# A change to a kernel

A Trainium2 kernel in raw Bass. Each change is traced through the code before it is run; then its result is given, and at the end why.

## The inputs

From the reference program:

~~~python
kernel_name = 'mk_prb_d1_jaxref_r8_7ed714'
~~~

The reference program's inputs, by name, type and shape:

~~~text
L0_attn_x: float32 [4, 512, 128]
L0_attn_nm_w1: float32 [128, 128]
L0_attn_nm_b1: float32 [128]
L0_attn_nm_w2: float32 [128, 128]
L0_attn_nm_b2: float32 [128]
L0_attn_q_w: float32 [128, 128]
L0_attn_q_b: float32 [128]
L0_attn_k_w: float32 [128, 128]
L0_attn_k_b: float32 [128]
L0_attn_v_w: float32 [128, 128]
L0_attn_v_b: float32 [128]
L0_ffn_gamma: float32 [128]
L0_ffn_beta: float32 [128]
L0_ffn_Wr: float32 [128, 8]
L0_ffn_br: float32 [8]
L0_ffn_W1: float32 [8, 128, 512]
L0_ffn_b1: float32 [8, 512]
L0_ffn_W2: float32 [8, 512, 128]
L0_ffn_b2: float32 [8, 128]
~~~

## The kernel

This version passes the check below. Parts that the changes do not touch are left out, as marked.

~~~python
import concourse.bass as bass
from concourse import mybir
from contextlib import ExitStack
def build(nc, x, nm_w1, nm_b1, nm_w2, nm_b2, q_w, q_b, k_w, k_b, v_w, v_b,
          gamma, beta, Wr, br, W1, b1, W2, b2, out):
    f32 = mybir.dt.float32
    i32 = mybir.dt.int32
    u32 = mybir.dt.uint32
    bf16 = mybir.dt.bfloat16
    ALU = mybir.AluOpType
    ACT = mybir.ActivationFunctionType
    AX = mybir.AxisListType.X
    P = 128
    B, S, H = x.shape
    E, _, F = W1.shape
    K = 2
    N = B * S
    TB = S // P
    NT = N // P
    FC = F // P
    HALF = 32
    WIN = P + 2 * HALF
    CH = WIN - P
    PADK = (TB + 1) * P
    EPS = 1e-5
    SCALE = float(H) ** -0.5
    NEG = -1e30
    ROW = H + 2
# ... lines 29 to 34 stand in the diff
    assert H == P and TB == 4 and MAXBLK == U * IT and N * K // P >= E
    xt = x.rearrange("b (t p) h -> p (b t) h", p=P)
    ot = out.rearrange("b (t p) h -> p (b t) h", p=P)
    disp = nc.dram_tensor("disp", [E * REG + P, ROW], f32, kind="Internal").ap()
# ... lines 39 to 41 left out
    with ctx:
        def sb(name, shape, dt=f32):
            return ctx.enter_context(nc.sbuf_tensor(name, shape, dt))
        def sem(name):
            return ctx.enter_context(nc.semaphore(name))
        ident = sb("ident", [P, P])
        upper = sb("upper", [P, P], bf16)
        ones = sb("ones", [P, P], bf16)
        minus_half = sb("minus_half", [P, TB])
        identb = sb("identb", [P, P], bf16)
        band = sb("band", [P, TB, WIN], bf16)
        iota_e = sb("iota_e", [P, E])
        region = sb("region", [P, E])
        iota_j = sb("iota_j", [1, MAXBLK])
        iota_128 = sb("iota_128", [1, NT])
        one_row = sb("one_row", [1, E])
# ... lines 58 to 66 stand in the diff
        NROWS = E * FC + E + 6
# ... lines 68 to 73 stand in the diff
        x_sb = sb("x_sb", [P, NT, H])
        xn = sb("xn", [P, NT, H])
        stats = sb("stats", [P, 2, NT, 6])
        mv = sb("mv", [P, 2, NT, 2])
# ... lines 78 to 81 left out
        zrow = sb("zrow", [P, NT, K, ROW])
# ... lines 83 to 91 left out
        oh = sb("oh", [P, NT, K, E])
        mask = sb("mask", [P, NT, E], bf16)
        msum = sb("msum", [P, B, E], bf16)
        before = sb("before", [P, B + 1, E], bf16)
# ... lines 96 to 103 stand in the diff
        incl = sb("incl", [1, E])
        past = sb("past", [1, MAXBLK, E])
        pastn = sb("pastn", [1, MAXBLK, E])
        eb = sb("eb", [1, MAXBLK])
        excl = sb("excl", [1, MAXBLK])
        jrel = sb("jrel", [1, MAXBLK])
        startf = sb("startf", [1, MAXBLK])
        start_i = sb("start_i", [1, MAXBLK], i32)
# ... lines 112 to 119 stand in the diff
        nmax = sb("nmax", [P, 2, TB])
        prob = sb("prob", [P, 2, TB, WIN])
        psums = sb("psums", [P, 2, TB])
# ... lines 123 to 129 stand in the diff
        c_tot = sb("c_tot", [H, 1])
# ... lines 131 to 136 stand in the diff
        xgT = sb("xgT", [H, U, P])
        w1c = sb("w1c", [H, U, F + FC])
        hT = sb("hT", [P, U, FC, P])
        ys = sb("ys", [P, U, H])
        yk = sb("yk", [P, K, NT, H])
        bank = [ctx.enter_context(nc.psum_tensor(f"bank{i}", [P, 512], f32)) for i in range(8)]
# ... lines 143 to 145 left out
        s_ps = [bank[i][:, :].rearrange("p (t c) -> p t c", t=2) for i in (0, 1)]
        pTa_ps, pTb_ps = tiles(2), tiles(3)
        logit_ps = bank[4][:, 0:NT * E].rearrange("p (t e) -> p t e", e=E)
        rank_ps = bank[4][:, NT * E:2 * NT * E].rearrange("p (t e) -> p t e", e=E)
        small_ps = bank[7]
        total_ps = bank[4][:, 2 * NT * E:2 * NT * E + E]
# ... lines 152 to 158 stand in the diff
        y_ps = tiles(7)
        x_in = [sem(f"x_in{b}") for b in range(B)]
        rows_in = sem("rows_in")
        w1_in = sem("w1_in")
        w2_in = sem("w2_in")
# ... lines 164 to 169 stand in the diff
        pads_out = sem("pads_out")
        sent = sem("sent")
        xg_in = [sem(f"xg_in{s}") for s in range(U)]
        y_out = [sem(f"y_out{s}") for s in range(U)]
        yk_in = [sem(f"yk_in{b}") for b in range(B)]
        stored = sem("stored")
# ... lines 176 to 201 stand in the diff
            for e in range(E):
                n = sp.value_load(count_i[0:1, e:e + 1], min_val=0, max_val=N)
                sp.dma_start(disp[bass.ds(n + e * REG, P), :], padrow[:, :]).then_inc(pads_out, 16)
            sp.wait_ge(pads_out, 16 * (E + 1))
            sp.wait_ge(sent, 16 * NT * K)
            def load_block(j, s):
                r = sp.value_load(start_i[0:1, bass.ds(j, 1)], min_val=0, max_val=E * REG)
                sp.dma_start(xg[:, s, :], disp[bass.ds(r, P), :]).then_inc(xg_in[s], 16)
            for s in range(U):
                load_block(s, s)
            with sp.Fori(1, IT) as it:
                for s in range(U):
                    sp.wait_ge(xgT_t, U * it - U + s + 1)
                    sp.wait_ge(meta_ok, U * it - U + s + 1)
                    load_block(U * it + s, s)
            for s in range(U):
                sp.wait_ge(y_out[s], 16 * IT)
            for b in range(0, B, 2):
                sp.dma_start(yk[:, 0, TB * b:TB * b + TB, :], yt[:, 0, TB * b:TB * b + TB, :]).then_inc(yk_in[b], 16)
                sp.dma_start(yk[:, 1, TB * b:TB * b + TB, :], yt[:, 1, TB * b:TB * b + TB, :]).then_inc(yk_in[b], 16)
            for b in range(B):
                sp.wait_ge(out_ok, b + 1)
                sp.dma_start(ot[:, TB * b:TB * b + TB, :], acc[:, TB * b:TB * b + TB, :]).then_inc(stored, 16)
            sp.wait_ge(stored, 16 * B)
        @block.gpsimd
# ... lines 227 to 264 stand in the diff
                                minus_half[:, :], ALU.pow).then_inc(done, 1)
                if l == 1:
                    pool.wait_ge(done, b + 1)
                    g.tensor_tensor(nmr[:, TB * b:TB * b + TB], negmean[:, TB * b:TB * b + TB],
                                    rstd[:, 1, TB * b:TB * b + TB], ALU.mult).then_inc(nmr_ok, 1)
            def send(b, k):
# ... lines 271 to 279 stand in the diff
                pool.wait_ge(pos_ok, b + 1)
                pool.wait_ge(gate_ok, b + 1)
                send(b, 0)
# ... lines 283 to 309 stand in the diff
            def norm1_stats(b):
                dve.wait_ge(x_in[b], 16)
                for t in range(TB * b, TB * b + TB):
                    last = v_.bn_stats(stats[:, 0, t, :], x_sb[:, t, :])
# ... lines 314 to 319 left out
                v_.tensor_scalar(veps[:, 0, TB * b:TB * b + TB], mv[:, 0, TB * b:TB * b + TB, 1], EPS, None,
                                 ALU.add).then_inc(var1, 1)
            def norm1_apply(b):
                dve.wait_ge(rstd1, b + 1)
# ... lines 324 to 337 left out
                v_.tensor_scalar(veps[:, 1, TB * b:TB * b + TB], mv[:, 1, TB * b:TB * b + TB, 1], EPS, None,
                                 ALU.add).then_inc(var2, 1)
            def choose(b):
                ts = slice(TB * b, TB * b + TB)
                dve.wait_ge(logit_t, b + 1)
                v_.tensor_tensor(lg[:, ts, :], logit_ps[:, ts, :], br_bc[:, :].unsqueeze(1).to_broadcast([P, TB, E]),
                                 ALU.add).then_inc(lg_ok, 1)
# ... lines 345 to 349 left out
                v_.tensor_tensor(rel[:, ts, :], best[:, ts, :], best[:, ts, 0:1].to_broadcast([P, TB, E]),
                                 ALU.subtract).then_inc(rel_ok, 1)
# ... lines 352 to 355 left out
                v_.tensor_copy(bidxf[:, ts, :], bidx[:, ts, 0:K]).then_inc(idxf_ok, 1)
# ... lines 357 to 362 left out
                v_.tensor_tensor(mask[:, ts, :], oh[:, ts, 0, :], oh[:, ts, 1, :], ALU.add).then_inc(mask_ok, 1)
                dve.wait_ge(mask_ok, b + 1)
                with nc.allow_low_precision("counts up to 16 are exact in bfloat16"):
                    v_.tensor_reduce(msum[:, b, :], mask[:, ts, :].rearrange("p t e -> p e t"), AX,
                                     ALU.add).then_inc(msum_ok, 1)
                dve.wait_ge(msum_ok, b + 1)
                v_.tensor_tensor(before[:, b + 1, :], before[:, b, :], msum[:, b, :], ALU.add).then_inc(before_ok, 1)
            def weights(b):
                ts = slice(TB * b, TB * b + TB)
                dve.wait_ge(erel_ok, b + 1)
                v_.tensor_reduce(esum[:, ts], erel[:, ts, :], AX, ALU.add).then_inc(esum_ok, 1)
                dve.wait_ge(esum_ok, b + 1)
                v_.reciprocal(einv[:, ts], esum[:, ts]).then_inc(einv_ok, 1)
                dve.wait_ge(einv_ok, b + 1)
                v_.tensor_tensor(zrow[:, ts, :, GATE], erel[:, ts, 0:K],
                                 einv[:, ts].unsqueeze(2).to_broadcast([P, TB, K]), ALU.mult).then_inc(gate_ok, 1)
            def place(b):
                ts = slice(TB * b, TB * b + TB)
                dve.wait_ge(rank_t, b + 1)
                v_.tensor_tensor(slot[:, ts, :], rank_ps[:, ts, :], region[:, :].unsqueeze(1).to_broadcast([P, TB, E]),
                                 ALU.add).then_inc(slot_ok, 1)
                dve.wait_ge(slot_ok, b + 1)
                v_.tensor_tensor(ohslot[:, ts, :, :], oh[:, ts, :, :],
                                 slot[:, ts, :].unsqueeze(2).to_broadcast([P, TB, K, E]), ALU.mult).then_inc(ohslot_ok, 1)
                dve.wait_ge(ohslot_ok, b + 1)
                with nc.allow_low_precision("whole numbers below 2 ** 24, summed in float32"):
# ... lines 389 to 408 stand in the diff
                norm1_stats(b)
                norm1_apply(b)
            dve.wait_ge(consts, 1)
            dve.wait_ge(br_in, 16)
            for b in range(B):
                choose(b)
                if b + 2 < B:
                    norm1_stats(b + 2)
                weights(b)
# ... lines 418 to 424 stand in the diff
                ins.then_inc(table, 1)
                dve.wait_ge(table, steps[0])
# ... lines 427 to 436 left out
            v_.tensor_reduce(eb[:, :], past[:, :, :], AX, ALU.add)
            after(v_.tensor_reduce(excl[:, :], pastn[:, :, :], AX, ALU.add))
            v_.tensor_scalar(expert_i[:, :], eb[:, :], float(E - 1), None, ALU.min)
            after(v_.tensor_tensor(jrel[:, :], iota_j[:, :], excl[:, :], ALU.subtract))
# ... lines 441 to 480 stand in the diff
            def relu_half(j, s):
                dve.wait_ge(h_t1, j + 1)
                dve.wait_ge(w1c_ok, j + 1)
                for c in range(FC // 2, FC):
# ... lines 485 to 490 stand in the diff
                if it is not None:
                    dve.wait_ge(y_out[s], 16 * it)
                v_.tensor_scalar(ys[:, s, :], y_ps[:, s, :], meta_g[:, s:s + 1], None, ALU.mult).then_inc(y_ok, 1)
            dve.wait_ge(W1_in, 16)
# ... lines 495 to 500 stand in the diff
                    take_w1(j + 2, (s + 2) % U)
# ... lines 502 to 507 stand in the diff
                for s in range(U):
# ... lines 509 to 541 stand in the diff
            def normed(b):
                act.wait_ge(nmr_ok, b + 1)
                act.wait_ge(xn_ok, b + 1)
                for t in range(TB * b, TB * b + TB):
                    last = a_.activation(zrow[:, t, :, 0:H], xn[:, t, :].unsqueeze(1).to_broadcast([P, K, H]),
                                         ACT.Identity, bias=nmr[:, t:t + 1], scale=rstd[:, 1, t:t + 1])
# ... lines 548 to 571 stand in the diff
                    xn_turned(b + 1)
                    normed(b + 1)
                    hidden(b + 1)
                act.wait_ge(v_t, b + 1)
                a_.activation(v[:, b, 0:TB, :], pv_ps, ACT.Copy)
                a_.activation(v[:, b, TB, :], gd_ps[:, 0, :], ACT.Copy).then_inc(v_ok, 1)
            act.wait_ge(W1_in, 16)
            a_.activation(W1x[:, :, F:F + FC], cols[:, 0:E * FC].rearrange("p (e c) -> p e c", c=FC),
                          ACT.Copy).then_inc(w1b_ok, 1)
            def exps(b):
                for h in range(2):
                    act.wait_ge(nmax_ok, 2 * b + h + 1)
                    for i in (2 * h, 2 * h + 1):
                        last = a_.activation(prob[:, b % 2, i, :], s_ps[h][:, i % 2, 0:WIN], ACT.Exp,
                                             bias=nmax[:, b % 2, i:i + 1], accum_out=psums[:, b % 2, i:i + 1])
# ... lines 587 to 598 stand in the diff
                              bias=cols[:, BE:BE + 1], scale=cols[:, GA:GA + 1]).then_inc(xgT_ok, 1)
            def relu_half(j, s):
# ... lines 601 to 619 left out
            for b in range(1, B, 2):
                act.dma_start(yk[:, 0, TB * b:TB * b + TB, :], yt[:, 0, TB * b:TB * b + TB, :]).then_inc(yk_in[b], 16)
                act.dma_start(yk[:, 1, TB * b:TB * b + TB, :], yt[:, 1, TB * b:TB * b + TB, :]).then_inc(yk_in[b], 16)
        @block.tensor
        def _(pe):
            t_ = nc.tensor
# ... lines 626 to 630 left out
            def hidden(b):
                pe.wait_ge(xnT_ok, b + 1)
                if b >= 1:
                    pe.wait_ge(k_ok, b)
                t_.matmul(bank[2][:, :], w1_sb[:, :], xnT[:, b % 2, :], start=True, stop=True).then_inc(h1_t, 1)
            pe.wait_ge(ident_ok, 1)
# ... lines 637 to 645 stand in the diff
            for b in range(B):
                pe.wait_ge(z_ok, b + 1)
                for i in range(TB):
# ... lines 649 to 657 stand in the diff
                for i in range(TB):
# ... lines 659 to 669 stand in the diff
                r = rank_ps[:, TB * b:TB * b + TB, :]
                t_.matmul(r, upper[:, :], mask[:, TB * b:TB * b + TB, :], start=True, stop=False, skip_group_check=True)
# ... lines 672 to 677 left out
                t_.matmul(r, ones[:, :], before[:, b:b + 1, :].to_broadcast([P, TB, E]),
                          start=False, stop=True, skip_group_check=True).then_inc(rank_t, 1)
                if b + 1 < B:
# ... lines 681 to 699 stand in the diff
            def scores(b):
                pe.wait_ge(q_ok, b + 1)
                for h in range(2):
# ... lines 703 to 708 left out
                    last.then_inc(s_t, 1)
            scores(0)
            pe.wait_ge(v_ok, B)
# ... lines 712 to 727 stand in the diff
                    pe.wait_ge(pTb_ok, b)
                for i in range(TB):
# ... lines 730 to 749 stand in the diff
                    pe.wait_ge(xgT_ok, j)
                t_.transpose(xgT_ps[:, s, :], xg[:, s, 0:H], ident[:, :]).then_inc(xgT_t, 1)
# ... lines 752 to 762 left out
            def second(j, s, e):
                pe.wait_ge(h_act_ok, j + 1)
                pe.wait_ge(h_dve_ok, j + 1)
# ... lines 766 to 780 stand in the diff
                if ahead2:
                    turn_block(j + 2, (s + 2) % U, 16 * it + 16 * ((s + 2) // U) + 16)
# ... lines 783 to 811 left out
~~~

## The check

Each version is built for the chip and then run in the instruction-level simulator with its race detector on. The run must end, and the outputs must be finite and agree with the reference within bounds. A version can fail by a data race, a semaphore race, a deadlock, NaN or inf, wrong values, a read of memory that it has not written, or a refusal by the build. The simulator fills memory that was never written with NaN and refuses most reads of bytes that still belong to an earlier tile.

## Change 1, to the kernel above

~~~diff
--- before.py
+++ after.py
@@ -29,6 +29,8 @@
     GATE, DEST = H, H + 1
     REG = N + P
     MAXBLK = (N * K - E) // P + E
+    POOL_SUMS = (2, 3)
+    CB = B - 2
     NOWHERE = 1 << 20
     U = 3
     IT = MAXBLK // U
@@ -58,9 +60,9 @@
         padrow = sb("padrow", [P, ROW])
         w1_sb = sb("w1_sb", [H, H])
         w2_sb = sb("w2_sb", [H, H])
-        wq_sb = sb("wq_sb", [H, H])
-        wk_sb = sb("wk_sb", [H, H])
-        wv_sb = sb("wv_sb", [H, H])
+        wkqv = sb("wkqv", [H, 3, H])
+        w2T = sb("w2T", [H, H])
+        fold = sb("fold", [H, 3, H])
         wr_sb = sb("wr_sb", [H, E])
         br_bc = sb("br_bc", [P, E])
         vb_bc = sb("vb_bc", [P, H])
@@ -68,6 +70,7 @@
         B2, NB1, NB2, QB, KB, GA, BE = E * FC, E * FC + E, NROWS - 5, NROWS - 4, NROWS - 3, NROWS - 2, NROWS - 1
         rows = sb("rows", [NROWS, H])
         cols = sb("cols", [P, NROWS])
+        kqb = sb("kqb", [P, 2])
         qbs = sb("qbs", [P, 1])
         W1x = sb("W1x", [H, E, F + FC])
         W2s = sb("W2s", [P, E, FC, H])
@@ -96,8 +99,6 @@
         slot = sb("slot", [P, NT, E])
         ohslot = sb("ohslot", [P, NT, K, E])
         pos = sb("pos", [P, NT, K], i32)
-        ohg = sb("ohg", [P, NT, K, E])
-        gfull = sb("gfull", [P, NT, E])
         over = sb("over", [1, E, NT])
         nblk = sb("nblk", [1, E])
         count_i = sb("count_i", [1, E], i32)
@@ -112,8 +113,7 @@
         expert_i = sb("expert_i", [1, MAXBLK], i32)
         xnT = sb("xnT", [H, 2, S])
         xn2T = sb("xn2T", [H, 2, S])
-        h1T = sb("h1T", [H, S])
-        mT = sb("mT", [H, 2, PADK])
+        h1T = sb("h1T", [H, 2, PADK])
         qT = sb("qT", [H, B, S])
         kT = sb("kT", [H, B, PADK])
         v = sb("v", [P, B, TB + 1, H])
@@ -123,7 +123,6 @@
         pinv = sb("pinv", [P, 2, TB])
         pTa = sb("pTa", [P, TB, P])
         pTb = sb("pTb", [CH, TB, P])
-        gT = sb("gT", [E, TB, P])
         acc = sb("acc", [P, NT, H])
         rb1 = sb("rb1", [P, E * FC])
         c_e = sb("c_e", [H, E])
@@ -131,6 +130,9 @@
         bc = sb("bc", [H, E])
         dT = sb("dT", [H, E])
         d_rows = sb("d_rows", [E, H])
+        d_rest = sb("d_rest", [E, 2, H])
+        d_part = sb("d_part", [E, 3, H], bf16)
+        d_terms = sb("d_terms", [3, E, H], bf16)
         xg = sb("xg", [P, U, ROW])
         meta_g = sb("meta_g", [P, U])
         meta_d = sb("meta_d", [P, MAXBLK], i32)
@@ -152,7 +154,10 @@
         cols_ps = small_ps[:, 0:NROWS]
         c_ps = small_ps[:, 136:136 + E]
         d_ps = small_ps[0:E, 256:256 + H]
-        gT_ps = bank[4][0:E, :].rearrange("p (t c) -> p t c", t=TB)
+        w2T_ps = bank[5][:, 0:H]
+        vb_ps = bank[7][:, 256:256 + H]
+        kqb_ps = bank[6][:, 0:2]
+        fold_ps = bank[3][:, 0:3 * H].rearrange("p (a c) -> p a c", a=3)
         pv_ps, gd_ps = tiles(5), tiles(6)
         h_ps = [[bank[i][:, 0:F // 2].rearrange("p (c t) -> p c t", t=P) for i in pair] for pair in ((0, 1), (2, 4), (5, 6))]
         xgT_ps = tiles(3)
@@ -164,6 +169,7 @@
         wr_in = sem("wr_in")
         br_in = sem("br_in")
         wa_in = sem("wa_in")
+        dt_in = sem("dt_in")
         vb_in = sem("vb_in")
         W1_in = sem("W1_in")
         W2_in = sem("W2_in")
@@ -176,26 +182,32 @@
         (consts, ident_ok, cols_t, cols_ok, stat1, var1, rstd1, xn_ok, stat2, var2, rstd2, nmr_ok, z_ok,
          xT_t, zT_t, xnT_ok, xn2T_ok, logit_t, lg_ok, best_ok, rel_ok, erel_ok, esum_ok, einv_ok, gate_ok,
          idx_ok, idxf_ok, oh_ok, mask_ok, msum_ok, before_ok, rank_t, slot_ok, ohslot_ok, pos_ok,
-         ohg_ok, gfull_ok, h1_t, h1_ok, m_t, m_ok, k_t, k_ok, q_t, q_ok, v_t, v_ok,
+         w2T_t, w2T_ok, fold_t, fold_ok, kqb_t, kqb_ok, vb_ok, h1_t, h1_ok, k_t, k_ok, q_t, q_ok, v_t, v_ok,
          total_t, table, table_ok, s_t, nmax_ok, prob_ok, pT_t, pTa_ok, pTb_ok, pinv_ok,
-         pv_t, attn_ok, gT_t, gT_ok, gd_t, acc_ok, base_ok, c_t, cstep, d_ready, dT_t, d_ok,
+         pv_t, xsum_ok, acc_ok, c_t, cstep, d_ready, dT_t, split, d_ok,
          xgT_t, xgT_ok, meta_ok, w1b_ok, w1c_ok, h_t0, h_t1, h_act_ok, h_dve_ok, y_t, y_ok, sum_ok, out_ok,
-         const_step, free_zero) = [sem(n) for n in (
+         const_step, free_zero, psum_ok) = [sem(n) for n in (
              "consts ident_ok cols_t cols_ok stat1 var1 rstd1 xn_ok stat2 var2 rstd2 nmr_ok z_ok "
              "xT_t zT_t xnT_ok xn2T_ok logit_t lg_ok best_ok rel_ok erel_ok esum_ok einv_ok gate_ok "
              "idx_ok idxf_ok oh_ok mask_ok msum_ok before_ok rank_t slot_ok ohslot_ok pos_ok "
-             "ohg_ok gfull_ok h1_t h1_ok m_t m_ok k_t k_ok q_t q_ok v_t v_ok "
+             "w2T_t w2T_ok fold_t fold_ok kqb_t kqb_ok vb_ok h1_t h1_ok k_t k_ok q_t q_ok v_t v_ok "
              "total_t table table_ok s_t nmax_ok prob_ok pT_t pTa_ok pTb_ok pinv_ok "
-             "pv_t attn_ok gT_t gT_ok gd_t acc_ok base_ok c_t cstep d_ready dT_t d_ok "
+             "pv_t xsum_ok acc_ok c_t cstep d_ready dT_t split d_ok "
              "xgT_t xgT_ok meta_ok w1b_ok w1c_ok h_t0 h_t1 h_act_ok h_dve_ok y_t y_ok sum_ok out_ok "
-             "const_step free_zero").split()]
+             "const_step free_zero psum_ok").split()]
         block = ctx.enter_context(nc.Block())
         @block.sync
         def _(sp):
-            for b in range(B):
+            def load_x(b):
                 sp.dma_start(x_sb[:, TB * b:TB * b + TB, :], xt[:, TB * b:TB * b + TB, :]).then_inc(x_in[b], 16)
-            sp.dma_start(rows[0:B2, :], b1.rearrange("e (c p) -> (e c) p", p=P)).then_inc(rows_in, 16)
-            sp.dma_start(rows[B2:B2 + E, :], b2).then_inc(rows_in, 16)
+            load_x(0)
+            sp.dma_start(w1_sb[:, :], nm_w1).then_inc(w1_in, 16)
+            load_x(1)
+            sp.dma_start(w2_sb[:, :], nm_w2).then_inc(w2_in, 16)
+            load_x(2)
+            for i, w in enumerate((k_w, q_w, v_w)):
+                sp.dma_start(wkqv[:, i, :], w).then_inc(wa_in, 16)
+            load_x(3)
             sp.wait_ge(consts, 1)
             sp.dma_start(disp[E * REG:E * REG + P, :], padrow[:, :]).then_inc(pads_out, 16)
             sp.wait_ge(table_ok, 1)
@@ -227,38 +239,40 @@
         def _(pool):
             g = nc.gpsimd
             g.memset(ident[:, :], 0.0)
-            g.memset(identb[:, :], 0.0)
-            g.memset(upper[:, :], 0.0)
-            g.memset(minus_half[:, :], -0.5)
-            g.memset(band[:, :, :], 0.0)
-            g.memset(padrow[:, :], 0.0).then_inc(const_step, 1)
+            g.memset(minus_half[:, :], -0.5).then_inc(const_step, 1)
             pool.wait_ge(const_step, 1)
             g.affine_select(out=ident[:, :], in_=ident[:, :], compare_op=ALU.not_equal, fill=1.0,
                             base=0, pattern=[[-1, P]], channel_multiplier=1).then_inc(ident_ok, 1)
-            g.affine_select(out=identb[:, :], in_=identb[:, :], compare_op=ALU.not_equal, fill=1.0,
-                            base=0, pattern=[[-1, P]], channel_multiplier=1)
-            g.memset(padrow[:, DEST:DEST + 1], float(NOWHERE))
-            g.affine_select(out=upper[:, :], in_=upper[:, :], compare_op=ALU.is_ge, fill=1.0,
-                            base=0, pattern=[[-1, P]], channel_multiplier=1)
-            g.affine_select(out=band[:, :, :], in_=band[:, :, :], compare_op=ALU.is_ge, fill=NEG,
-                            base=0, pattern=[[0, TB], [1, WIN]], channel_multiplier=-1).then_inc(const_step, 1)
-            pool.wait_ge(const_step, 2)
-            g.affine_select(out=band[:, :, :], in_=band[:, :, :], compare_op=ALU.is_ge, fill=NEG,
-                            base=2 * HALF, pattern=[[0, TB], [-1, WIN]], channel_multiplier=1).then_inc(const_step, 1)
-            pool.wait_ge(const_step, 3)
-            g.memset(band[:, 0, 0:HALF], NEG)
-            g.memset(band[:, TB - 1, HALF + P:WIN], NEG)
-            g.iota(iota_e[:, :], pattern=[[1, E]], base=0, channel_multiplier=0,
-                   allow_small_or_imprecise_dtypes=True)
-            g.iota(region[:, :], pattern=[[REG, E]], base=0, channel_multiplier=0,
-                   allow_small_or_imprecise_dtypes=True)
-            g.iota(iota_j[:, :], pattern=[[1, MAXBLK]], base=0, channel_multiplier=0,
-                   allow_small_or_imprecise_dtypes=True)
-            g.iota(iota_128[:, :], pattern=[[P, NT]], base=0, channel_multiplier=0,
-                   allow_small_or_imprecise_dtypes=True)
-            g.iota(zrow[:, :, :, DEST:DEST + 1].rearrange("p t k o -> p t (k o)"),
-                   pattern=[[P, NT], [N, K]], base=0, channel_multiplier=1,
-                   allow_small_or_imprecise_dtypes=True).then_inc(consts, 1)
+            def constants():
+                g.memset(identb[:, :], 0.0)
+                g.memset(upper[:, :], 0.0)
+                g.memset(band[:, :, :], 0.0)
+                g.memset(padrow[:, :], 0.0).then_inc(const_step, 1)
+                pool.wait_ge(const_step, 2)
+                g.affine_select(out=identb[:, :], in_=identb[:, :], compare_op=ALU.not_equal, fill=1.0,
+                                base=0, pattern=[[-1, P]], channel_multiplier=1)
+                g.memset(padrow[:, DEST:DEST + 1], float(NOWHERE))
+                g.affine_select(out=upper[:, :], in_=upper[:, :], compare_op=ALU.is_ge, fill=1.0,
+                                base=0, pattern=[[-1, P]], channel_multiplier=1)
+                g.affine_select(out=band[:, :, :], in_=band[:, :, :], compare_op=ALU.is_ge, fill=NEG,
+                                base=0, pattern=[[0, TB], [1, WIN]], channel_multiplier=-1).then_inc(const_step, 1)
+                g.iota(iota_e[:, :], pattern=[[1, E]], base=0, channel_multiplier=0,
+                       allow_small_or_imprecise_dtypes=True)
+                g.iota(region[:, :], pattern=[[REG, E]], base=0, channel_multiplier=0,
+                       allow_small_or_imprecise_dtypes=True)
+                g.iota(iota_j[:, :], pattern=[[1, MAXBLK]], base=0, channel_multiplier=0,
+                       allow_small_or_imprecise_dtypes=True)
+                g.iota(iota_128[:, :], pattern=[[P, NT]], base=0, channel_multiplier=0,
+                       allow_small_or_imprecise_dtypes=True)
+                g.iota(zrow[:, :, :, DEST:DEST + 1].rearrange("p t k o -> p t (k o)"),
+                       pattern=[[P, NT], [N, K]], base=0, channel_multiplier=1,
+                       allow_small_or_imprecise_dtypes=True)
+                pool.wait_ge(const_step, 3)
+                g.affine_select(out=band[:, :, :], in_=band[:, :, :], compare_op=ALU.is_ge, fill=NEG,
+                                base=2 * HALF, pattern=[[0, TB], [-1, WIN]], channel_multiplier=1).then_inc(const_step, 1)
+                pool.wait_ge(const_step, 4)
+                g.memset(band[:, 0, 0:HALF], NEG)
+                g.memset(band[:, TB - 1, HALF + P:WIN], NEG).then_inc(consts, 1)
             def inverse_root(l, b, var, done):
                 pool.wait_ge(var, b + 1)
                 g.tensor_tensor(rstd[:, l, TB * b:TB * b + TB], veps[:, l, TB * b:TB * b + TB],
@@ -271,9 +285,11 @@
                 for t in range(TB * b, TB * b + TB):
                     g.indirect_dma_start(disp[:, :], bass.IndirectOffsetOnAxis(ap=pos[:, t, k:k + 1], axis=0),
                                          zrow[:, t, k, :], None).then_inc(sent, 16)
-            for b in range(2):
-                inverse_root(0, b, var1, rstd1)
-                inverse_root(1, b, var2, rstd2)
+            inverse_root(0, 0, var1, rstd1)
+            constants()
+            inverse_root(1, 0, var2, rstd2)
+            inverse_root(0, 1, var1, rstd1)
+            inverse_root(1, 1, var2, rstd2)
             for b in range(B):
                 if b + 2 < B:
                     inverse_root(0, b + 2, var1, rstd1)
@@ -283,27 +299,18 @@
                 if b + 2 < B:
                     inverse_root(1, b + 2, var2, rstd2)
                 send(b, 1)
-            def take_meta(j, s, value):
-                pool.wait_ge(xg_in[s], value)
-                g.tensor_copy(meta_g[:, s:s + 1], xg[:, s, GATE:GATE + 1])
-                g.tensor_copy(meta_d[:, j:j + 1], xg[:, s, DEST:DEST + 1]).then_inc(meta_ok, 1)
             def send_back(j, s):
                 pool.wait_ge(y_ok, j + 1)
+                pool.wait_ge(meta_ok, j + 1)
                 g.indirect_dma_start(ysel[:, :], bass.IndirectOffsetOnAxis(ap=meta_d[:, j:j + 1], axis=0),
                                      ys[:, s, :], None, bounds_check=K * N - 1, oob_is_err=False).then_inc(y_out[s], 16)
-            pool.wait_ge(vb_in, 16)
-            for b in range(B):
-                a = acc[:, TB * b:TB * b + TB, :]
-                pool.wait_ge(acc_ok, b + 1)
-                g.tensor_tensor(a, a, x_sb[:, TB * b:TB * b + TB, :], ALU.add).then_inc(base_ok, 1)
-                pool.wait_ge(base_ok, 2 * b + 1)
-                g.tensor_tensor(a, a, vb_bc[:, :].unsqueeze(1).to_broadcast([P, TB, H]), ALU.add).then_inc(base_ok, 1)
-            for s in range(U):
-                take_meta(s, s, 16)
             for j in range(MAXBLK):
                 send_back(j, j % U)
-                if j + U < MAXBLK:
-                    take_meta(j + U, j % U, 16 * (j // U) + 32)
+            for b in POOL_SUMS:
+                ts = slice(TB * b, TB * b + TB)
+                pool.wait_ge(yk_in[b], 32)
+                pool.wait_ge(acc_ok, B)
+                g.tensor_tensor(acc[:, ts, :], acc[:, ts, :], yk[:, 0, ts, :], ALU.add).then_inc(psum_ok, 1)
         @block.vector
         def _(dve):
             v_ = nc.vector
@@ -389,20 +396,16 @@
                     v_.tensor_reduce(pos[:, ts, :].rearrange("p t k -> p (t k)"),
                                      ohslot[:, ts, :, :].rearrange("p t k e -> p (t k) e"), AX,
                                      ALU.add).then_inc(pos_ok, 1)
-            def spread(b):
-                ts = slice(TB * b, TB * b + TB)
-                dve.wait_ge(gate_ok, b + 1)
-                v_.tensor_tensor(ohg[:, ts, :, :].rearrange("p t k e -> p (t k) e"),
-                                 oh[:, ts, :, :].rearrange("p t k e -> p (t k) e"),
-                                 zrow[:, ts, :, GATE:GATE + 1].rearrange("p t k o -> p (t k) o").to_broadcast([P, TB * K, E]),
-                                 ALU.mult).then_inc(ohg_ok, 1)
-                dve.wait_ge(ohg_ok, b + 1)
-                v_.tensor_tensor(gfull[:, ts, :], ohg[:, ts, 0, :], ohg[:, ts, 1, :], ALU.add).then_inc(gfull_ok, 1)
+            def maxima(b):
+                for h in range(2):
+                    dve.wait_ge(s_t, 2 * b + h + 1)
+                    v_.tensor_reduce(nmax[:, b % 2, 2 * h:2 * h + 2], s_ps[h][:, :, 0:WIN], AX, ALU.max,
+                                     negate=True).then_inc(nmax_ok, 1)
             v_.memset(before[:, 0, :], 0.0)
             v_.memset(ones[:, :], 1.0)
             v_.memset(one_row[:, :], 1.0)
-            v_.memset(mT[:, :, 0:HALF], 0.0)
-            v_.memset(mT[:, :, HALF + S:PADK], 0.0)
+            v_.memset(h1T[:, :, 0:HALF], 0.0)
+            v_.memset(h1T[:, :, HALF + S:PADK], 0.0)
             v_.memset(kT[:, :, 0:HALF], 0.0)
             v_.memset(kT[:, :, HALF + S:PADK], 0.0).then_inc(free_zero, 1)
             for b in range(2):
@@ -418,7 +421,11 @@
                 place(b)
                 if b + 2 < B:
                     norm1_apply(b + 2)
-                spread(b)
+                if b == 0:
+                    dve.wait_ge(vb_in, 16)
+                    dve.wait_ge(kqb_t, 1)
+                    v_.tensor_tensor(vb_bc[:, :], vb_bc[:, :], vb_ps, ALU.add).then_inc(vb_ok, 1)
+            maxima(0)
             steps = [0]
             def after(ins):
                 steps[0] += 1
@@ -441,40 +448,52 @@
             after(v_.tensor_scalar(startf[:, :], eb[:, :], float(REG), None, ALU.mult))
             after(v_.scalar_tensor_tensor(startf[:, :], jrel[:, :], float(P), startf[:, :], ALU.mult, ALU.add))
             v_.tensor_scalar(start_i[:, :], startf[:, :], float(E * REG), None, ALU.min).then_inc(table_ok, 1)
-            dve.wait_ge(c_t, 1)
-            v_.tensor_tensor(c_e[:, :], c_ps, cols[:, B2:B2 + E], ALU.add).then_inc(cstep, 1)
-            dve.wait_ge(cstep, 1)
-            v_.tensor_reduce(c_tot[:, :], c_e[:, :], AX, ALU.add)
-            v_.tensor_tensor(bc[:, :], cols[:, B2:B2 + E], c_e[:, :], ALU.subtract).then_inc(cstep, 1)
-            dve.wait_ge(cstep, 2)
-            v_.tensor_scalar(dT[:, :], bc[:, :], c_tot[:, 0:1], None, ALU.add).then_inc(d_ready, 1)
-            def maxima(b):
-                for h in range(2):
-                    dve.wait_ge(s_t, 2 * b + h + 1)
-                    v_.tensor_reduce(nmax[:, b % 2, 2 * h:2 * h + 2], s_ps[h][:, :, 0:WIN], AX, ALU.max,
-                                     negate=True).then_inc(nmax_ok, 1)
+            def constant_rows():
+                dve.wait_ge(c_t, 1)
+                v_.tensor_tensor(c_e[:, :], c_ps, cols[:, B2:B2 + E], ALU.add).then_inc(cstep, 1)
+                dve.wait_ge(cstep, 1)
+                v_.tensor_reduce(c_tot[:, :], c_e[:, :], AX, ALU.add)
+                v_.tensor_tensor(bc[:, :], cols[:, B2:B2 + E], c_e[:, :], ALU.subtract).then_inc(cstep, 1)
+                dve.wait_ge(cstep, 2)
+                v_.tensor_scalar(dT[:, :], bc[:, :], c_tot[:, 0:1], None, ALU.add).then_inc(d_ready, 1)
+            def split_rows():
+                dve.wait_ge(dT_t, 1)
+                v_.tensor_copy(d_rows[:, :], d_ps).then_inc(split, 1)
+                dve.wait_ge(split, 1)
+                v_.tensor_copy(d_part[:, 0, :], d_rows[:, :]).then_inc(split, 1)
+                dve.wait_ge(split, 2)
+                v_.tensor_tensor(d_rest[:, 0, :], d_rows[:, :], d_part[:, 0, :], ALU.subtract).then_inc(split, 1)
+                dve.wait_ge(split, 3)
+                v_.tensor_copy(d_part[:, 1, :], d_rest[:, 0, :]).then_inc(split, 1)
+                dve.wait_ge(split, 4)
+                v_.tensor_tensor(d_rest[:, 1, :], d_rest[:, 0, :], d_part[:, 1, :], ALU.subtract).then_inc(split, 1)
+                dve.wait_ge(split, 5)
+                v_.tensor_copy(d_part[:, 2, :], d_rest[:, 1, :]).then_inc(d_ok, 1)
             def attention_end(b):
-                ts = slice(TB * b, TB * b + TB)
+                xs = x_sb[:, TB * b:TB * b + TB, :]
+                v_.tensor_tensor(xs, xs, xn[:, TB * b:TB * b + TB, :], ALU.add).then_inc(xsum_ok, 1)
                 dve.wait_ge(pT_t, b + 1)
-                if b == 0:
-                    dve.wait_ge(dT_t, 1)
-                    v_.tensor_copy(d_rows[:, :], d_ps).then_inc(d_ok, 1)
                 v_.tensor_copy(pTb[:, :, :], pTb_ps[0:CH, :, :]).then_inc(pTb_ok, 1)
                 v_.reciprocal(pinv[:, b % 2, :], psums[:, b % 2, :]).then_inc(pinv_ok, 1)
+                dve.wait_ge(xsum_ok, 2 * b + 1)
+                dve.wait_ge(vb_ok, 1)
+                v_.tensor_tensor(xs, xs, vb_bc[:, :].unsqueeze(1).to_broadcast([P, TB, H]), ALU.add).then_inc(xsum_ok, 1)
+                dve.wait_ge(xsum_ok, 2 * b + 2)
                 dve.wait_ge(pinv_ok, b + 1)
                 dve.wait_ge(pv_t, b + 1)
                 for i in range(TB):
                     t = TB * b + i
-                    last = v_.scalar_tensor_tensor(acc[:, t, :], pv_ps[:, i, :], pinv[:, b % 2, i:i + 1], xn[:, t, :],
+                    last = v_.scalar_tensor_tensor(acc[:, t, :], pv_ps[:, i, :], pinv[:, b % 2, i:i + 1], x_sb[:, t, :],
                                                    ALU.mult, ALU.add)
-                last.then_inc(attn_ok, 1)
-                dve.wait_ge(attn_ok, b + 1)
-                v_.tensor_tensor(acc[:, ts, :], gd_ps, acc[:, ts, :], ALU.add).then_inc(acc_ok, 1)
-            maxima(0)
+                last.then_inc(acc_ok, 1)
             for b in range(B):
                 if b + 1 < B:
                     maxima(b + 1)
+                if b == CB:
+                    constant_rows()
                 attention_end(b)
+                if b == CB:
+                    split_rows()
             def take_w1(j, s):
                 e = dve.value_load(expert_i[0:1, bass.ds(j, 1)], min_val=0, max_val=E - 1)
                 v_.tensor_copy(w1c[:, s, :], W1x[:, bass.ds(e, 1), :].rearrange("p o f -> p (o f)")).then_inc(w1c_ok, 1)
@@ -485,6 +504,10 @@
                     last = v_.tensor_scalar(hT[:, s, c, :], h_ps[s][1][:, c - FC // 2, :], w1c[:, s, F + c:F + c + 1], 0.0,
                                             ALU.add, ALU.max)
                 last.then_inc(h_dve_ok, 1)
+            def take_meta(j, s, value):
+                dve.wait_ge(xg_in[s], value)
+                v_.tensor_copy(meta_g[:, s:s + 1], xg[:, s, GATE:GATE + 1])
+                v_.tensor_copy(meta_d[:, bass.ds(j, 1)], xg[:, s, DEST:DEST + 1]).then_inc(meta_ok, 1)
             def weigh(j, s, it):
                 dve.wait_ge(y_t, j + 1)
                 dve.wait_ge(meta_ok, j + 1)
@@ -495,6 +518,8 @@
             dve.wait_ge(w1b_ok, 1)
             take_w1(0, 0)
             take_w1(1, 1)
+            take_meta(0, 0, 16)
+            take_meta(1, 1, 16)
             relu_half(0, 0)
             def expert_step(j, s, it, ahead2, ahead1):
                 if ahead2:
@@ -502,6 +527,9 @@
                 if ahead1:
                     relu_half(j + 1, (s + 1) % U)
                 weigh(j, s, it)
+                if ahead2:
+                    loads = (s + 2) // U + 1
+                    take_meta(j + 2, (s + 2) % U, 16 * loads if it is None else 16 * it + 16 * loads)
             for s in range(U):
                 expert_step(s, s, None, True, True)
             with dve.Fori(1, IT - 1) as it:
@@ -509,33 +537,27 @@
                     expert_step(U * it + s, s, it, True, True)
             for s in range(U):
                 expert_step(U * (IT - 1) + s, s, IT - 1, s + 2 < U, s + 1 < U)
-            for n, b in enumerate(range(B)):
+            for b in range(B):
                 ts = slice(TB * b, TB * b + TB)
                 dve.wait_ge(yk_in[b], 32)
-                dve.wait_ge(base_ok, 2 * B)
-                v_.tensor_tensor(acc[:, ts, :], acc[:, ts, :], yk[:, 0, ts, :], ALU.add).then_inc(sum_ok, 1)
-                dve.wait_ge(sum_ok, n + 1)
+                if b in POOL_SUMS:
+                    dve.wait_ge(psum_ok, POOL_SUMS.index(b) + 1)
+                else:
+                    v_.tensor_tensor(acc[:, ts, :], acc[:, ts, :], yk[:, 0, ts, :], ALU.add).then_inc(sum_ok, 1)
+                    dve.wait_ge(sum_ok, b + 1)
                 v_.tensor_tensor(acc[:, ts, :], acc[:, ts, :], yk[:, 1, ts, :], ALU.add).then_inc(out_ok, 1)
         @block.scalar
         def _(act):
             a_ = nc.scalar
             for i, src in enumerate((nm_b1, nm_b2, q_b, k_b, gamma, beta)):
                 act.dma_start(rows[NB1 + i:NB1 + i + 1, :], src.unsqueeze(0)).then_inc(rows_in, 16)
-            act.dma_start(w1_sb[:, :], nm_w1).then_inc(w1_in, 16)
-            act.dma_start(w2_sb[:, :], nm_w2).then_inc(w2_in, 16)
+            act.dma_start(rows[0:B2, :], b1.rearrange("e (c p) -> (e c) p", p=P)).then_inc(rows_in, 16)
+            act.dma_start(rows[B2:B2 + E, :], b2).then_inc(rows_in, 16)
             act.dma_start(wr_sb[:, :], Wr).then_inc(wr_in, 16)
             act.dma_start(br_bc[:, :], br.partition_broadcast(P)).then_inc(br_in, 16)
-            act.dma_start(wk_sb[:, :], k_w).then_inc(wa_in, 16)
-            act.dma_start(wq_sb[:, :], q_w).then_inc(wa_in, 16)
-            act.dma_start(wv_sb[:, :], v_w).then_inc(wa_in, 16)
             act.dma_start(vb_bc[:, :], v_b.partition_broadcast(P)).then_inc(vb_in, 16)
             act.dma_start(W2s[:, :, :, :], W2.rearrange("e (c p) h -> p e c h", p=P)).then_inc(W2_in, 16)
             act.dma_start(W1x[:, :, 0:F], W1.rearrange("e h f -> h e f")).then_inc(W1_in, 16)
-            act.wait_ge(cols_t, 1)
-            a_.activation(cols[:, :], cols_ps, ACT.Copy).then_inc(cols_ok, 1)
-            act.wait_ge(cols_ok, 1)
-            a_.activation(qbs[:, :], cols[:, QB:QB + 1], ACT.Copy, scale=SCALE)
-            a_.activation(rb1[:, :], cols[:, 0:E * FC], ACT.Relu).then_inc(cols_ok, 1)
             def xn_turned(b):
                 act.wait_ge(xT_t, b + 1)
                 a_.activation(xnT[:, b % 2, :], xT_ps.rearrange("p t c -> p (t c)"), ACT.Copy).then_inc(xnT_ok, 1)
@@ -548,24 +570,35 @@
                 last.then_inc(z_ok, 1)
             def hidden(b):
                 act.wait_ge(h1_t, b + 1)
-                a_.activation(h1T[:, :], bank[2][:, :], ACT.Relu, bias=cols[:, NB1:NB1 + 1]).then_inc(h1_ok, 1)
+                a_.activation(h1T[:, b % 2, HALF:HALF + S], bank[2][:, :], ACT.Relu,
+                              bias=cols[:, NB1:NB1 + 1]).then_inc(h1_ok, 1)
             xn_turned(0)
+            act.wait_ge(cols_t, 1)
+            a_.activation(cols[:, :], cols_ps, ACT.Copy).then_inc(cols_ok, 1)
+            act.wait_ge(w2T_t, 1)
+            a_.activation(w2T[:, :], w2T_ps, ACT.Copy).then_inc(w2T_ok, 1)
+            act.wait_ge(cols_ok, 1)
+            a_.activation(rb1[:, :], cols[:, 0:E * FC], ACT.Relu).then_inc(cols_ok, 1)
+            act.wait_ge(free_zero, 1)
+            hidden(0)
             normed(0)
-            hidden(0)
-            act.wait_ge(free_zero, 1)
-            act.wait_ge(cols_ok, 2)
+            act.wait_ge(fold_t, 1)
+            a_.activation(fold[:, :, :], fold_ps, ACT.Copy).then_inc(fold_ok, 1)
+            act.wait_ge(kqb_t, 1)
+            a_.activation(kqb[:, 0:1], kqb_ps[:, 0:1], ACT.Identity, bias=cols[:, KB:KB + 1])
+            a_.activation(kqb[:, 1:2], kqb_ps[:, 1:2], ACT.Identity, bias=cols[:, QB:QB + 1]).then_inc(kqb_ok, 1)
+            act.wait_ge(kqb_ok, 1)
+            a_.activation(qbs[:, :], kqb[:, 1:2], ACT.Copy, scale=SCALE).then_inc(kqb_ok, 1)
+            act.wait_ge(kqb_ok, 2)
             for b in range(B):
                 act.wait_ge(zT_t, b + 1)
                 a_.activation(xn2T[:, b % 2, :], zT_ps.rearrange("p t c -> p (t c)"), ACT.Identity,
                               bias=cols[:, BE:BE + 1], scale=cols[:, GA:GA + 1]).then_inc(xn2T_ok, 1)
-                act.wait_ge(m_t, b + 1)
-                a_.activation(mT[:, b % 2, HALF:HALF + S], bank[3][:, :], ACT.Identity,
-                              bias=cols[:, NB2:NB2 + 1]).then_inc(m_ok, 1)
                 act.wait_ge(rel_ok, b + 1)
                 a_.activation(erel[:, TB * b:TB * b + TB, :], rel[:, TB * b:TB * b + TB, :], ACT.Exp).then_inc(erel_ok, 1)
                 act.wait_ge(k_t, b + 1)
                 a_.activation(kT[:, b, HALF:HALF + S], bank[2][:, :], ACT.Identity,
-                              bias=cols[:, KB:KB + 1]).then_inc(k_ok, 1)
+                              bias=kqb[:, 0:1]).then_inc(k_ok, 1)
                 act.wait_ge(q_t, b + 1)
                 a_.activation(qT[:, b, :], bank[3][:, :], ACT.Identity, bias=qbs[:, 0:1], scale=SCALE).then_inc(q_ok, 1)
                 if b + 1 < B:
@@ -587,12 +620,14 @@
                     last.then_inc(prob_ok, 1)
             exps(0)
             for b in range(B):
-                act.wait_ge(gT_t, b + 1)
-                a_.activation(gT[:, :, :], gT_ps, ACT.Copy).then_inc(gT_ok, 1)
                 act.wait_ge(pT_t, b + 1)
                 a_.activation(pTa[:, :, :], pTa_ps, ACT.Copy).then_inc(pTa_ok, 1)
                 if b + 1 < B:
                     exps(b + 1)
+                if b == CB:
+                    act.wait_ge(d_ok, 1)
+                    for i in range(3):
+                        act.dma_start(d_terms[i:i + 1, :, :], d_part[:, i, :]).then_inc(dt_in, 16)
             def turn_block(j, s):
                 act.wait_ge(xgT_t, j + 1)
                 a_.activation(xgT[:, s, :], xgT_ps[:, s, :], ACT.Identity,
@@ -637,9 +672,18 @@
             turn_xn(0)
             pe.wait_ge(rows_in, 16 * 8)
             t_.transpose(cols_ps, rows[:, :], ident[0:NROWS, 0:NROWS]).then_inc(cols_t, 1)
+            pe.wait_ge(w2_in, 16)
+            t_.transpose(w2T_ps, w2_sb[:, :], ident[:, :]).then_inc(w2T_t, 1)
             pe.wait_ge(w1_in, 16)
             hidden(0)
-            pe.wait_ge(w2_in, 16)
+            pe.wait_ge(w2T_ok, 1)
+            pe.wait_ge(wa_in, 48)
+            t_.matmul(fold_ps, w2T[:, :], wkqv[:, :, :], start=True, stop=True).then_inc(fold_t, 1)
+            pe.wait_ge(cols_ok, 2)
+            for i in range(2):
+                t_.matmul(kqb_ps[:, i:i + 1], wkqv[:, i, :], cols[:, NB2:NB2 + 1], start=True, stop=True)
+            t_.matmul(vb_ps, cols[:, NB2:NB2 + 1].to_broadcast([H, P]), wkqv[:, 2, :],
+                      start=True, stop=True).then_inc(kqb_t, 1)
             pe.wait_ge(wr_in, 16)
             pe.wait_ge(free_zero, 1)
             pe.wait_ge(consts, 1)
@@ -649,9 +693,9 @@
                     last = t_.transpose(zT_ps[:, i, :], zrow[:, TB * b + i, 0, 0:H], ident[:, :])
                 last.then_inc(zT_t, 1)
                 pe.wait_ge(h1_ok, b + 1)
-                if b >= 1:
-                    pe.wait_ge(q_ok, b)
-                t_.matmul(bank[3][:, :], w2_sb[:, :], h1T[:, :], start=True, stop=True).then_inc(m_t, 1)
+                if b == 0:
+                    pe.wait_ge(fold_ok, 1)
+                t_.matmul(bank[2][:, :], fold[:, 0, :], h1T[:, b % 2, HALF:HALF + S], start=True, stop=True).then_inc(k_t, 1)
                 pe.wait_ge(xn2T_ok, b + 1)
                 if b >= 1:
                     pe.wait_ge(slot_ok, b)
@@ -659,11 +703,9 @@
                     last = t_.matmul(logit_ps[:, TB * b + i, :], xn2T[:, b % 2, i * P:(i + 1) * P], wr_sb[:, :],
                                      start=True, stop=True)
                 last.then_inc(logit_t, 1)
-                if b == 0:
-                    pe.wait_ge(wa_in, 48)
-                pe.wait_ge(m_ok, b + 1)
-                t_.matmul(bank[2][:, :], wk_sb[:, :], mT[:, b % 2, HALF:HALF + S], start=True, stop=True).then_inc(k_t, 1)
-                t_.matmul(bank[3][:, :], wq_sb[:, :], mT[:, b % 2, HALF:HALF + S], start=True, stop=True).then_inc(q_t, 1)
+                if b >= 1:
+                    pe.wait_ge(q_ok, b)
+                t_.matmul(bank[3][:, :], fold[:, 1, :], h1T[:, b % 2, HALF:HALF + S], start=True, stop=True).then_inc(q_t, 1)
                 if b + 1 < B:
                     turn_xn(b + 1)
                 pe.wait_ge(mask_ok, b + 1)
@@ -681,19 +723,12 @@
                     hidden(b + 1)
                 if b >= 1:
                     pe.wait_ge(v_ok, b)
+                else:
+                    pe.wait_ge(kqb_ok, 1)
                 for i in range(TB + 1):
-                    last = t_.matmul(pv_ps[:, i, :] if i < TB else gd_ps[:, 0, :], mT[:, b % 2, i * P:(i + 1) * P],
-                                     wv_sb[:, :], start=True, stop=True)
+                    last = t_.matmul(pv_ps[:, i, :] if i < TB else gd_ps[:, 0, :], h1T[:, b % 2, i * P:(i + 1) * P],
+                                     fold[:, 2, :], start=True, stop=True)
                 last.then_inc(v_t, 1)
-                if b == B - 2:
-                    pe.wait_ge(cols_ok, 2)
-                    pe.wait_ge(W2_in, 16)
-                for e in range(max(0, b - B + 2) * E // 2, max(0, b - B + 3) * E // 2):
-                    for c in range(FC):
-                        last = t_.matmul(c_ps[:, e:e + 1], W2s[:, e, c, :], rb1[:, e * FC + c:e * FC + c + 1],
-                                         start=(c == 0), stop=(c == FC - 1))
-                if b == B - 1:
-                    last.then_inc(c_t, 1)
             pe.wait_ge(before_ok, B)
             pe.wait_ge(slot_ok, B)
             t_.matmul(total_ps, ones[:, :], before[:, B, :], start=True, stop=True).then_inc(total_t, 1)
@@ -712,16 +747,14 @@
             for b in range(B):
                 if b + 1 < B:
                     scores(b + 1)
-                if b == 0:
-                    pe.wait_ge(d_ready, 1)
-                    t_.transpose(d_ps, dT[:, :], ident[:, :]).then_inc(dT_t, 1)
-                    pe.wait_ge(table, 1)
-                pe.wait_ge(gfull_ok, b + 1)
-                if b >= 1:
-                    pe.wait_ge(gT_ok, b)
-                for i in range(TB):
-                    last = t_.transpose(gT_ps[:, i, :], gfull[:, TB * b + i, :], ident[:, :])
-                last.then_inc(gT_t, 1)
+                if b == CB:
+                    pe.wait_ge(W2_in, 16)
+                    pe.wait_ge(vb_ok, 1)
+                    for e in range(E):
+                        for c in range(FC):
+                            last = t_.matmul(c_ps[:, e:e + 1], W2s[:, e, c, :], rb1[:, e * FC + c:e * FC + c + 1],
+                                             start=(c == 0), stop=(c == FC - 1))
+                    last.then_inc(c_t, 1)
                 pe.wait_ge(prob_ok, 2 * b + 2)
                 if b >= 1:
                     pe.wait_ge(pTa_ok, b)
@@ -730,20 +763,17 @@
                     t_.transpose(pTa_ps[:, i, :], prob[:, b % 2, i, 0:P], ident[:, :])
                     last = t_.transpose(pTb_ps[0:CH, i, :], prob[:, b % 2, i, P:WIN], ident[:, :])
                 last.then_inc(pT_t, 1)
-                if b == 0:
-                    pe.wait_ge(d_ok, 1)
-                pe.wait_ge(gT_ok, b + 1)
+                pe.wait_ge(pTa_ok, b + 1)
+                pe.wait_ge(pTb_ok, b + 1)
                 if b >= 1:
                     pe.wait_ge(acc_ok, b)
-                for i in range(TB):
-                    last = t_.matmul(gd_ps[:, i, :], gT[:, i, :], d_rows[:, :], start=True, stop=True)
-                last.then_inc(gd_t, 1)
-                pe.wait_ge(pTa_ok, b + 1)
-                pe.wait_ge(pTb_ok, b + 1)
                 for i in range(TB):
                     t_.matmul(pv_ps[:, i, :], pTa[:, i, :], v[:, b, i, :], start=True, stop=False)
                     last = t_.matmul(pv_ps[:, i, :], pTb[:, i, :], v[0:CH, b, i + 1, :], start=False, stop=True)
                 last.then_inc(pv_t, 1)
+                if b == CB:
+                    pe.wait_ge(d_ready, 1)
+                    t_.transpose(d_ps, dT[:, :], ident[:, :]).then_inc(dT_t, 1)
             def turn_block(j, s, value):
                 pe.wait_ge(xg_in[s], value)
                 if not isinstance(j, int) or j >= 1:
@@ -766,15 +796,17 @@
                 if not isinstance(j, int) or j >= 1:
                     pe.wait_ge(y_ok, j)
                 for c in range(FC):
-                    last = t_.matmul(y_ps[:, s, :], hT[:, s, c, :],
+                    t_.matmul(y_ps[:, s, :], hT[:, s, c, :],
                                      W2s[:, bass.ds(e, 1), c, :].rearrange("p o h -> p (o h)"),
-                                     start=(c == 0), stop=(c == FC - 1))
-                last.then_inc(y_t, 1)
+                                     start=(c == 0), stop=False)
+                t_.matmul(y_ps[:, s, :], ones[0:3, :], d_terms[:, bass.ds(e, 1), :].rearrange("p o h -> p (o h)"),
+                          start=False, stop=True).then_inc(y_t, 1)
             pe.wait_ge(table_ok, 1)
             turn_block(0, 0, 16)
             turn_block(1, 1, 16)
             first(0, 0)
             pe.wait_ge(acc_ok, B)
+            pe.wait_ge(dt_in, 48)
             def expert_step(it, s, ahead2, ahead1):
                 j = U * it + s
                 e = expert_of(j)
~~~

### Trace

1. Hunks in order.
- Constants: POOL_SUMS (2, 3), CB = B - 2.
- Buffers: wkqv, w2T, fold, kqb, d_rest, d_part, d_terms are new. h1T becomes [H, 2, PADK]. mT, gT, ohg, gfull go.
- PSUM views: w2T_ps bank 5, vb_ps bank 7 columns 256.., kqb_ps bank 6, fold_ps bank 3 (384 columns).
- Semaphores: dt_in, w2T, fold, kqb, vb_ok, xsum_ok, split, psum_ok are new. attn_ok, base_ok, m, gT, gd, ohg and gfull go.
- SP: loads reordered, weights moved here.
- Pool: constants() split out. take_meta and the acc additions leave. Two final sums arrive.
- DVE: maxima(0) earlier, vb_bc addition, constant_rows and split_rows at CB, attention_end with x_sb, take_meta.
- ACT: copies of w2T, fold, kqb, and the d_terms DMAs.
- PE: fold matmuls, K/Q/V from h1T, a fifth term in `second`.

2. Algebra. `fold_ps` is w2T.T @ wkqv = w2 @ [wk, wq, wv]. Used as lhsT it gives (h1 w2 wk)^T. The lost bias enters as wk.T b2 in `kqb_ps[:, 0]` with KB, and likewise for column 1 with QB, then SCALE. The order (k_w, q_w, v_w) matches indices 0, 1, 2. For V the lost b2 @ wv is constant over tokens. Normalised probabilities sum to 1, pad columns are masked by NEG, and h1T pads are zero, so adding vb_ps once to vb_bc is exact.

3. Expert constants. Previously the sum of gate times d_rows[e] was added through gfull. Now d is added to y_ps before `meta_g` scales it. The sum is the same. d is split into three bf16 parts: residues d - hi, then minus mid, so the error is near fp32. `ones[0:3, :]` with d_terms[3, H] sums the three partitions onto 128 rows. Both operands are bf16, the accumulation is fp32, and start=False adds where the first matmul set the bits.

4. Pool constants. const_step is 1 at minus_half, 2 at padrow, 3 at the first band select, 4 at the second; the waits are 1, 2, 3, 4. Does inverse_root(0, 0) read minus_half before it is written? `pool.wait_ge(const_step, 1)` stands before it. Band edges are set after wait 4, and consts comes last.
Pool/DVE order: rstd1(0), constants, var2(0), var1(1), var2(1). DVE runs stats and apply for 0 and then for 1, so each wait is met.

5. Start of PE and ACT. rows_in receives 6 + 2 DMAs, 128 = 16 * 8. PE: cols transpose, w2 transpose, hidden(0), wait w2T_ok, fold, wait cols_ok 2, kqb and vb. ACT: cols, w2T, rb1 (cols_ok 2), free_zero, hidden(0), normed(0), fold, kqb. nmr_ok 1 comes from Pool without PE's later work. No cycle.

6. Banks. Bank 7: vb_ps is written after `pe.wait_ge(cols_ok, 2)`, so ACT has left it. c_ps waits for vb_ok, and d_ps waits for d_ready, which follows the c_ps read. y_ps comes after `dt_in` 48, hence after d_ok. Bank 3: q(0) follows fold_ok. Bank 6: V(0) waits kqb_ok 1, set by the second of two in-order ACT reads. Bank 5: w2T_ok precedes. Bank 2: k follows h1_ok b+1, and hidden(b+1) follows k_ok b+1. The Trainium skill's page on PSUM makes two engines in one bank and quadrant an error; each pair above has a wait.

7. `pe.wait_ge(table, 1)` was removed. It guarded total_ps in bank 4 against gT_ps. The next PE write to bank 4 is now the block-1 hidden layer, after `pe.wait_ge(table_ok, 1)`. The gap is covered.

8. h1T slots. ACT hidden(2) writes slot 0, last read by values(0). PE issues hidden(2) in iteration 1 after values(0), and the Trainium skill's TensorE page says matmuls complete in program order, so h1_t 3 implies those reads ended. hidden(1) uses slot 1. xn2T(b) follows zT_t b+1, issued after logits of b-1.

9. maxima(0) before the table. PE issues total and then scores(0), whose printed wait is q_ok 1. The remaining lines of scores are left out. The old PE also reached scores(0) before waiting on table, so no dependence on the table result is printed.

10. CB = 2 with B = 4. DVE maxima(3) needs s_t 8 from scores(3), issued first in PE's b = 2. constant_rows needs c_t, next on PE with W2_in and vb_ok. PE then waits prob_ok 6, from exps(2), fed by maxima(2) earlier. ACT does pTa, exps(3), then waits d_ok. PE finishes pv, has d_ready, and transposes; DVE attention_end(2) ends with pv_t 3, then split_rows. PE b = 3 needs prob_ok 8, already given. This chain runs through. split counts 1..5 match the waits.

11. psums slot reuse: exps(b+1) waits on maxima(b+1), which DVE issues after attention_end(b-1), so its reciprocal has finished. attention_end: xsum_ok waits are 2b+1 and 2b+2, for 2 increments a block. x_sb's Pool reader is gone. `scalar_tensor_tensor` has one PSUM tensor input, which is legal.

12. take_meta values. Blocks 0, 1: 16. From s = 0, it None: block 2, slot 2, 16. s = 1: block 3, slot 0, 32. s = 2: block 4, slot 1, 32. it = 1, s = 0: block 5, slot 2, 16 + 16 = 32. Last trip, s = 0: slot 2, 16 * IT. SP's reload of slot s waits for its meta_ok and xgT_t, so no later load can fill the count. Is meta_g overwritten early? take_meta(j+2) follows weigh(j), whose wait for y_t j+1 stands behind PE's wait for y_ok j in `second`, so the slot's old block j-1 has been weighed before. No cycle: block j+2's load needs meta_ok j, long met.

13. Final sums. Pool waits yk_in 32 and acc_ok 4, and DVE waits psum_ok 1, 2 for b = 2, 3. For b = 0, 1 base_ok is gone; does DVE still order against its own acc writes? PE waits acc_ok B before expert steps and DVE then waits y_t, so the order is carried.

14. Builder rules. `d_terms[i:i + 1, :, :]` is [1, E, H] against `d_part[:, i, :]` [E, H]: equal element counts and order, different rank. The Trainium skill does not say that a DMA needs equal ranks, and its DMA page describes transfers whose two sides split dims differently. The DMA moves bf16 to bf16, so ACT issue involves no cast. The vb lhsT has step 0 in its free dimension, [128, 128], within 4-D patterns. fold's N is 384 ≤ 512. SBUF growth is small: mT, gT, ohg, gfull leave while h1T, fold, w2T and the d buffers come.

15. No ordering, count or value fault was found. The riskiest access is the three-row d_terms matmul fed by the ACT DMAs; `pe.wait_ge(dt_in, 48)` closes its data order, leaving only the builder's view of the differing ranks. The forecast is a pass.

Verdict before the run: it passes the check (chance of passing: 80 in 100).

### Result

The version passed the check.

## Why change 1 passed

A near version failed with a data race:

~~~text
PsumBankConflict: PSUM bank conflict (core 0): Activation READ(bank7) and the earlier PE WRITE(bank7) both use PSUM bank 7, partitions 0-31, and nothing orders them: the earlier instruction is PE instruction #6 and engine Activation is only synchronized with PE instructions through #5.
Prior Instruction I-1593 :  PE Matmult wait:S[w2_in]>=16 out=[dt.float32@bank7_set+128:[[512, 128], [1, 128]]] in=[dt.float32@ident_set:[[128, 128], [1, 128]], dt.float32@w2_sb_set:[[128, 128], [1, 128]]] start_tensor_calc=True stop_tensor_calc=True is_transpose=True tile_size=(128, 128) tile_position=(0, 0)  update:S[w2T_t]++1
[cut]
~~~

From that version to this one:

~~~diff
--- before.py
+++ after.py
@@ -155,7 +155,7 @@
         c_ps = small_ps[:, 136:136 + E]
         d_ps = small_ps[0:E, 256:256 + H]
-        w2T_ps = bank[7][:, 128:256]
-        vb_ps = bank[7][:, 256:384]
-        kqb_ps = bank[7][:, 384:386]
+        w2T_ps = bank[5][:, 0:H]
+        vb_ps = bank[7][:, 256:256 + H]
+        kqb_ps = bank[6][:, 0:2]
         fold_ps = bank[3][:, 0:3 * H].rearrange("p (a c) -> p a c", a=3)
         pv_ps, gd_ps = tiles(5), tiles(6)
@@ -724,4 +724,6 @@
                 if b >= 1:
                     pe.wait_ge(v_ok, b)
+                else:
+                    pe.wait_ge(kqb_ok, 1)
                 for i in range(TB + 1):
                     last = t_.matmul(pv_ps[:, i, :] if i < TB else gd_ps[:, 0, :], h1T[:, b % 2, i * P:(i + 1) * P],
@@ -748,4 +750,5 @@
                 if b == CB:
                     pe.wait_ge(W2_in, 16)
+                    pe.wait_ge(vb_ok, 1)
                     for e in range(E):
                         for c in range(FC):
~~~

The easiest place to break was PSUM bank 7 in the opening phase. PE writes `cols_ps` there with a transpose (`.then_inc(cols_t, 1)`), Activation copies it out after `act.wait_ge(cols_t, 1)`, and PE goes straight on to the `w2T` transpose after waiting only for `w2_in`.

In the near version `w2T_ps = bank[7][:, 128:256]`. Its message names PE #6 writing `bank7_set+128` while the Activation read of bank 7 is synchronised only through #5. The read is likely the `cols_ps` copy and #5 the `cols` transpose. The columns differ, but the bank and partitions 0-31 are shared. The rule comes from the message and from the PSUM page: two engines in one bank and quadrant must be ordered.

Here `w2T_ps = bank[5][:, 0:H]` takes that write out of bank 7. `vb_ps` stays there, behind `pe.wait_ge(cols_ok, 2)`. The `c_ps` matmuls follow the DVE read of `vb_ps` through `pe.wait_ge(vb_ok, 1)`. `kqb_ps` is in bank 6, apart from the DVE read of `vb_ps`, and `pe.wait_ge(kqb_ok, 1)` holds the first `gd_ps` write until Activation has read it. Reuse of bank 5 by the first `pv_ps` matmuls follows `pe.wait_ge(w2T_ok, 1)`. What dropping either of the two added waits alone would do is not run.

The trace in hindsight. The forecast was right. Step 6 decided it: it walks banks 7, 3, 6, 5 and 2 and closes each new use with a printed wait, although step 15 ranks the `d_terms` matmul as riskier. Recounted: `rows_in` 128, `s_t` 8 and `prob_ok` 6 for CB = 2, five `split` increments, `take_meta` values 16, 32, 32, 32 and 16 * IT. The pass settles step 14's doubt about differing DMA ranks for the builder and simulator, and says nothing of the chip. Step 9 rested partly on left-out lines of `scores`. Step 6's bank 5 also needs the banks of `xT_ps`, whose definition is not printed.

To carry over. When a change adds short-lived PSUM results to a bank already in use, check for each new write that every other engine's earlier read in that bank and quadrant is ordered before it, even where the columns are disjoint.
